# First raw-Bass version of the whole gated GNN: dense count matrix built on chip, five GRU steps pipelined over five engines, and a slow fallback branch

A Trainium2 kernel in raw Bass, reviewed for correctness before it was run.

## The reference

~~~python
import numpy as np
import jax
import jax.numpy as jnp
def _softmax(x, axis=-1):
    return jax.nn.softmax(x, axis=axis)
def _gelu(x):
    return jax.nn.gelu(x, approximate=True)
def _silu(x):
    return jax.nn.silu(x)
def _sigmoid(x):
    return jax.nn.sigmoid(x)
def _layernorm(x, axis=-1, eps=1e-05):
    m = jnp.mean(x, axis=axis, keepdims=True)
    v = jnp.var(x, axis=axis, keepdims=True)
    return (x - m) / jnp.sqrt(v + eps)
def _scatter_add(tgt, idx, src, axis=0):
    return tgt.at[idx].add(src)
def _segment_sum(src, seg, n):
    return jax.ops.segment_sum(src, seg, n)
kernel_name = 'mk_gnn_preln_d1_gnn_r32_934935'
def setup_inputs(seed: int=0):
    np.random.seed(seed)
    _w = jnp.asarray
    def _rec_inputs():
        import jax
        import jax.numpy as jnp
        _gk = jax.random.key(seed)
        x = -0.0003713 + 1 * jax.random.normal(jax.random.fold_in(_gk, 1), (3125, 128), jnp.float32)
        _s = jax.random.randint(jax.random.fold_in(_gk, 2), (50000,), 0, 3125, jnp.int32)
        _d = jax.random.randint(jax.random.fold_in(_gk, 3), (50000,), 0, 3125, jnp.int32)
        _loop = jnp.arange(3125, dtype=jnp.int32)
        src = jnp.concatenate([_s, _d, _loop])
        dst = jnp.concatenate([_d, _s, _loop])
        _o = jnp.argsort(dst, stable=True)
        src = src[_o]
        dst = dst[_o]
        return (x, src, dst)
    x, src, dst = _rec_inputs()
    def _L0_gnn_setup():
        import jax, jax.numpy as jnp
        import numpy as np
        N_NODES = 3125
        N_EDGES = 18750
        H = 128
        NUM_STEPS = 5
        key = jax.random.key(seed)
        ks = jax.random.split(key, 8)
        s = 0.05
        return {'x': jax.random.normal(ks[0], (N_NODES, H), dtype=jnp.float32), 'edge_index': jax.random.randint(ks[1], (2, N_EDGES), 0, N_NODES, dtype=jnp.int64), 'W_msg': jax.random.normal(ks[2], (H, H), dtype=jnp.float32) * s, 'b_msg': jax.random.normal(ks[3], (H,), dtype=jnp.float32) * s, 'W_ih': jax.random.normal(ks[4], (3 * H, H), dtype=jnp.float32) * s, 'W_hh': jax.random.normal(ks[5], (3 * H, H), dtype=jnp.float32) * s, 'b_ih': jax.random.normal(ks[6], (3 * H,), dtype=jnp.float32) * s, 'b_hh': jax.random.normal(ks[7], (3 * H,), dtype=jnp.float32) * s}
    _L0_gnn_all = _L0_gnn_setup()
    _L0_gnn_in = {k: v for k, v in _L0_gnn_all.items() if k in ('W_msg', 'b_msg', 'W_ih', 'W_hh', 'b_ih', 'b_hh')}
    del _L0_gnn_all
    return {'x': x, 'src': src, 'dst': dst, 'L0_gnn_W_msg': _L0_gnn_in['W_msg'], 'L0_gnn_b_msg': _L0_gnn_in['b_msg'], 'L0_gnn_W_ih': _L0_gnn_in['W_ih'], 'L0_gnn_W_hh': _L0_gnn_in['W_hh'], 'L0_gnn_b_ih': _L0_gnn_in['b_ih'], 'L0_gnn_b_hh': _L0_gnn_in['b_hh']}
def reference(x, src, dst, L0_gnn_W_msg, L0_gnn_b_msg, L0_gnn_W_ih, L0_gnn_W_hh, L0_gnn_b_ih, L0_gnn_b_hh):
    import jax
    import jax.numpy as jnp
    def _L0_gnn_ref(x, edge_index, W_msg, b_msg, W_ih, W_hh, b_ih, b_hh):
        import jax, jax.numpy as jnp
        import numpy as np
        N_NODES = 3125
        N_EDGES = 18750
        H = 128
        NUM_STEPS = 5
        num_nodes = x.shape[0]
        row, col = (edge_index[0], edge_index[1])
        def step(h, _):
            messages = h[col] @ W_msg.T + b_msg
            agg = jax.ops.segment_sum(messages, row, num_segments=num_nodes)
            gi = agg @ W_ih.T + b_ih
            gh = h @ W_hh.T + b_hh
            i_r, i_z, i_n = jnp.split(gi, 3, axis=-1)
            h_r, h_z, h_n = jnp.split(gh, 3, axis=-1)
            r = jax.nn.sigmoid(i_r + h_r)
            z = jax.nn.sigmoid(i_z + h_z)
            n = jnp.tanh(i_n + r * h_n)
            h_new = (1.0 - z) * n + z * h
            return (h_new, None)
        h, _ = jax.lax.scan(step, x, None, length=NUM_STEPS)
        return h
    edge_index = jnp.stack([src, dst])
    h = jnp.maximum(_layernorm(x, axis=-1), 0.0)
    x = x + _L0_gnn_ref(h, edge_index, L0_gnn_W_msg, L0_gnn_b_msg, L0_gnn_W_ih, L0_gnn_W_hh, L0_gnn_b_ih, L0_gnn_b_hh)
    return x
_drawn_inputs = setup_inputs
def setup_inputs(seed=0):
    import zlib
    import numpy as np
    out = dict(_drawn_inputs(seed))
    spreads = {}
    factors = {}
    for name, (base, spread) in spreads.items():
        noise = np.random.default_rng([zlib.crc32(name.encode()), seed]).standard_normal(out[name].shape)
        drawn = base * np.exp(spread * noise) if base else spread * noise
        out[name] = jnp.asarray(drawn.astype(out[name].dtype))
    for name, factor in factors.items():
        out[name] = (out[name] * factor).astype(out[name].dtype)
    return out
~~~

## The kernel

A first version; none has passed the check yet.

The kernel turns the sorted edge list into a dense 3125×3125 fp16 count matrix using one-hot matmuls over 256-edge windows. It keeps that matrix in SBUF, so each aggregation becomes a matmul of split fp16 messages against it. Five GRU steps run over seven 512-column tiles, with PE, ACT and DVE overlapped through hand-placed semaphores and the reset, candidate and update products issued in the order their consumers need them. A flag computed on chip selects a gather-based fallback if any window overflows.

~~~python
import concourse.bass as bass
from concourse import mybir
from contextlib import ExitStack
def gnn_gated_recurrent_kernel(nc, x, src, dst, W_msg, b_msg, W_ih, W_hh, b_ih, b_hh, out):
    f32, f16, i32 = mybir.dt.float32, mybir.dt.float16, mybir.dt.int32
    ALU, ACT, AX = mybir.AluOpType, mybir.ActivationFunctionType, mybir.AxisListType
    N, H = x.shape
    E = src.shape[0]
    STEPS = 5
    P = 128
    NCH = (N + P - 1) // P
    LASTP = N - (NCH - 1) * P
    TW = 512
    NT = (N + TW - 1) // TW
    TQ = TW // P
    RS = N + 1
    WIDTH = [min(TW, N - TW * j) for j in range(NT)]
    CHUNKS = [[(k, min(P, N - P * k)) for k in range(TQ * j, min(TQ * j + TQ, NCH))] for j in range(NT)]
    BLK = 5
    NB = N // BLK
    RH = 25
    RL = N // RH
    SW, LW = 128, RL + 1
    CAP = 256
    NS = CAP // P
    BG = 125
    NG = NB // BG
    SEG = 256
    NSMP = E // SEG
    BATCH = 5
    GRP = 25
    NGRP = NB // GRP
    BPG = GRP // BATCH
    DIV_MUL, DIV_SHIFT = 4195, 19
    assert N == NB * BLK == RH * RL and NB == NG * BG and BLK * RH == 125
    assert all((r * DIV_MUL) >> DIV_SHIFT == r // RL for r in range(N)) and N * DIV_MUL < 2 ** 24
    ET = E // 125
    assert ET * 125 == E and STEPS % 2 == 1
    adj_dram = nc.dram_tensor("adj_scratch", [N, N], f16).ap()
    counts_dram = adj_dram.rearrange("(b c) (h l) -> (c h) b l", c=BLK, l=RL)
    msg_dram = nc.dram_tensor("msg_scratch", [N, H], f32).ap()
    with ExitStack() as ctx:
        def sb(name, shape, dt):
            return ctx.enter_context(nc.sbuf_tensor(name, shape, dt))
        def sem(name):
            return ctx.enter_context(nc.semaphore(name))
        adj = sb("adj", [P, NCH * RS], f16)
        hT = sb("hT", [P, RS], f32)
        msgs = sb("msgs", [P, 2 * NCH * 2 * H], f16)
        work = sb("work", [P, 5, TW], f32)
        aggT, rS, zS, nS, tS = (work[:, i, :] for i in range(5))
        WmT = sb("WmT", [P, H], f32)
        WihT = sb("WihT", [P, 3, H], f32)
        WhhT = sb("WhhT", [P, 3, H], f32)
        ident = sb("ident", [P, P], f32)
        iota = sb("iota", [P, P], f16)
        ones = sb("ones", [1, P], f32)
        bmrow = sb("bmrow", [1, H], f32)
        bcol = sb("bcol", [P, 8], f32)
        brz = sb("brz", [P, 2], f32)
        bnd = sb("bnd", [P, 4], f32)
        bndi = bnd[:, :].bitcast(i32)
        flag = sb("flag", [1, 1], i32)
        g_idx = sb("g_idx", [P, 1], i32)
        small = sb("small", [P, 40], f32)
        invs = bnd[:, 3:4]
        early = adj[:, :].bitcast(f32)
        take = [0]
        def carve(n, dt=f32):
            a = early[:, take[0]:take[0] + n]
            take[0] += n
            return a if dt is f32 else a.bitcast(dt)
        xs = carve(NCH * H).rearrange("p (k f) -> p k f", f=H)
        wnat = carve(7 * H).rearrange("p (k f) -> p k f", f=H)
        bnst = carve(NCH * 6).rearrange("p (k s) -> p k s", s=6)
        bnmv = carve(NCH * 2).rearrange("p (k s) -> p k s", s=2)
        lnve, lnsd, lnrs, lnnm = (carve(NCH) for _ in range(4))
        smp_i = carve(NSMP, i32)
        smp_f = carve(NSMP)
        junk = carve(SEG * 2)
        seg_i = carve(NG * SEG, i32).rearrange("p (g e) -> p g e", g=NG)
        seg_f = carve(NG * SEG).rearrange("p (g e) -> p g e", g=NG)
        dst_i = carve(NG * CAP, i32).rearrange("p (g e) -> p g e", g=NG)
        src_i = carve(NG * CAP, i32).rearrange("p (g e) -> p g e", g=NG)
        cl_f = carve(NG * CAP).rearrange("p (g e) -> p g e", g=NG)
        rm_i = carve(NG * CAP, i32).rearrange("p (g e) -> p g e", g=NG)
        rh_i = carve(NG * CAP, i32).rearrange("p (g e) -> p g e", g=NG)
        sk_f = carve(NG * CAP).rearrange("p (g e) -> p g e", g=NG)
        sc_f = carve(NG * CAP).rearrange("p (g e) -> p g e", g=NG)
        lk_f = carve(NG * CAP).rearrange("p (g e) -> p g e", g=NG)
        blk_i = carve(NG, i32)
        off_i = carve(NG, i32)
        start_i = carve(NG, i32)
        blk_f, cnt_a, off_f, cnt_b, start_f = (small[:, 5 * i:5 * i + 5] for i in range(5))
        nlow, nhigh, nval, onecol, tot = (small[:, 25 + i:26 + i] for i in range(5))
        assert take[0] < (NCH - 1) * RS // 2
        keys = work[:, :, :].rearrange("p a b -> p (a b)").bitcast(f16)
        skey = keys[:, 0:NB * NS * 2]
        lkey = keys[:, NB * NS * 2:2 * NB * NS * 2]
        OHN = BATCH * NS
        oh_mem = [msgs[:, 2 * GRP * RL:], msgs[:, 2 * GRP * RL + OHN * (SW + LW):], adj[:, (NCH - 1) * RS:]]
        ohS = [m[:, 0:OHN * SW].rearrange("p (t j) -> p t j", t=OHN) for m in oh_mem]
        ohL = [m[:, OHN * SW:OHN * (SW + LW)].rearrange("p (t j) -> p t j", t=OHN) for m in oh_mem]
        stage = msgs[:, 0:2 * GRP * RL]
        g_iota = early[:, 0:N]
        g_one = early[:, N:2 * N]
        g_dst = early[:, 2 * N:2 * N + ET].bitcast(i32)
        g_srci = early[:, 2 * N + ET:2 * N + 2 * ET].bitcast(i32)
        g_src = early[:, 2 * N + 2 * ET:2 * N + 3 * ET]
        g_msg = early[:, 7 * ET + 2 * N:7 * ET + 2 * N + H]
        g_agg = early[:, 8 * ET + 2 * N:8 * ET + 3 * N]
        g_node = early[:, 8 * ET + 3 * N:8 * ET + 3 * N + NCH * H]
        ps = ctx.enter_context(nc.psum_tensor("ps", [P, 8, TW], f32))
        pflat = ps[:, :, :].rearrange("p b n -> p (b n)")
        psAgg = [ps[:, 0, :], ps[:, 1, :]]
        psR, psZ, psI, psH, psM = (ps[:, i, :] for i in range(2, 7))
        psX = ps[:, 7, :]
        blkps = [pflat[:, 2 * TW * i:2 * TW * (i + 1)].rearrange("p (b j) -> p b j", j=P) for i in range(3)]
        consts = sem("consts")
        x_padded = sem("x_padded")
        x_loaded = sem("x_loaded")
        w_loaded = sem("w_loaded")
        b_loaded = sem("b_loaded")
        smp_loaded = sem("smp_loaded")
        smp_conv = sem("smp_conv")
        smp_spread = sem("smp_spread")
        coarse_off = sem("coarse_off")
        seg_loaded = sem("seg_loaded")
        fine_off = sem("fine_off")
        win_loaded = sem("win_loaded")
        dv = sem("dv")
        ln_var = sem("ln_var")
        ln_sd = sem("ln_sd")
        ln_scale = sem("ln_scale")
        x_normed = sem("x_normed")
        xT_ready = sem("xT_ready")
        h0_ready = sem("h0_ready")
        wT_ready = sem("wT_ready")
        wT_copied = sem("wT_copied")
        wm_scaled = sem("wm_scaled")
        bm_ready = sem("bm_ready")
        keys_ready = sem("keys_ready")
        keyT_ready = sem("keyT_ready")
        keyT_copied = sem("keyT_copied")
        nval_ready = sem("nval_ready")
        nval_summed = sem("nval_summed")
        flag_ready = sem("flag_ready")
        onehots_ready = sem("onehots_ready")
        blocks_done = sem("blocks_done")
        counts_staged = sem("counts_staged")
        stage_written = sem("stage_written")
        adj_loaded = sem("adj_loaded")
        last_cleared = sem("last_cleared")
        agg_done = sem("agg_done")
        aggT_ready = sem("aggT_ready")
        r_summed = sem("r_summed")
        z_summed = sem("z_summed")
        n_summed = sem("n_summed")
        r_ready = sem("r_ready")
        z_ready = sem("z_ready")
        gated = sem("gated")
        n_arg = sem("n_arg")
        n_ready = sem("n_ready")
        h_minus_n = sem("h_minus_n")
        z_times = sem("z_times")
        h_ready = sem("h_ready")
        msg_done = sem("msg_done")
        msg_hi = sem("msg_hi")
        msg_lo = sem("msg_lo")
        x_again = sem("x_again")
        outT_done = sem("outT_done")
        out_added = sem("out_added")
        out_written = sem("out_written")
        g_consts = sem("g_consts")
        g_edges = sem("g_edges")
        g_conv = sem("g_conv")
        g_index = sem("g_index")
        g_node_ready = sem("g_node_ready")
        g_node_sum = sem("g_node_sum")
        g_node_written = sem("g_node_written")
        g_gathered = sem("g_gathered")
        g_onehot = sem("g_onehot")
        g_tile_done = sem("g_tile_done")
        g_copied = sem("g_copied")
        block = ctx.enter_context(nc.Block())
        def mpart(par, k, part):
            return par * (NCH * 2 * H) + (k * 2 + part) * H
        @block.sync
        def _(sp):
            ctx.enter_context(nc.allow_non_contiguous_dma(reason="samples and bias columns: a few hundred single elements"))
            sp.dma_start(smp_i[0:1, :], dst[0:NSMP * SEG].rearrange("(a n s) -> a n s", a=1, s=SEG)[:, :, SEG - 1]
                         ).then_inc(smp_loaded, 16)
            sp.dma_start(xs[:, 0:NCH - 1, :], x[0:(NCH - 1) * P, :].rearrange("(k p) f -> p k f", p=P)
                         ).then_inc(x_loaded, 16)
            sp.wait_ge(x_padded, 1)
            sp.dma_start(xs[0:LASTP, NCH - 1, :], x[(NCH - 1) * P:N, :]).then_inc(x_loaded, 16)
            sp.dma_start(wnat[:, 0, :], W_msg).then_inc(w_loaded, 16)
            sp.dma_start(wnat[:, 1:4, :], W_ih.rearrange("(g p) f -> p g f", p=P)).then_inc(w_loaded, 16)
            sp.dma_start(wnat[:, 4:7, :], W_hh.rearrange("(g p) f -> p g f", p=P)).then_inc(w_loaded, 16)
            sp.dma_start(bcol[:, 0:3], b_ih.rearrange("(g p) -> p g", p=P)).then_inc(b_loaded, 16)
            sp.dma_start(bcol[:, 3:6], b_hh.rearrange("(g p) -> p g", p=P)).then_inc(b_loaded, 16)
            sp.dma_start(bcol[:, 6:7], b_msg.rearrange("(p a) -> p a", a=1)).then_inc(b_loaded, 16)
            sp.wait_ge(flag_ready, 1)
            fast = sp.value_load(flag[0:1, 0:1], min_val=0, max_val=1)
            with sp.If(fast):
                def write_counts(g, first):
                    sp.wait_ge(counts_staged, BPG * (g + 1))
                    if not first:
                        sp.wait_ge(stage_written, 32 * g)
                    slot = stage[:, bass.ds((g % 2) * (GRP * RL), GRP * RL)].rearrange("p (b j) -> p b j", j=RL)
                    to = counts_dram[:, bass.ds(g * GRP, GRP), :]
                    sp.dma_start(to[0:120], slot[0:120]).then_inc(stage_written, 16)
                    sp.dma_start(to[120:125], slot[120:125]).then_inc(stage_written, 16)
                write_counts(0, True)
                with sp.Fori(1, NGRP) as g:
                    write_counts(g, False)
                sp.wait_ge(agg_done, NT * (STEPS - 1))
                xres = msgs[:, mpart(1, 0, 0):].bitcast(f32).rearrange("p (k f) -> p k f", f=H)
                sp.dma_start(xres[:, 0:NCH - 1, :], x[0:(NCH - 1) * P, :].rearrange("(k p) f -> p k f", p=P)
                             ).then_inc(x_again, 16)
                sp.dma_start(xres[0:LASTP, NCH - 1, :], x[(NCH - 1) * P:N, :]).then_inc(x_again, 16)
                for j in range(NT):
                    sp.wait_ge(out_added, j + 1)
                    k0, n = CHUNKS[j][0][0], len(CHUNKS[j])
                    if WIDTH[j] == TW:
                        sp.dma_start(out[TW * j:TW * (j + 1), :].rearrange("(k p) f -> p k f", p=P),
                                     xres[:, k0:k0 + n, :]).then_inc(out_written, 16)
                    else:
                        sp.dma_start(out[TW * j:N, :], xres[0:LASTP, k0, :]).then_inc(out_written, 16)
                sp.wait_ge(out_written, 16 * NT)
            with sp.Else():
                sp.dma_start(g_dst[0:125, :], dst.rearrange("(p t) -> p t", t=ET)).then_inc(g_edges, 16)
                sp.dma_start(g_srci[0:125, :], src.rearrange("(p t) -> p t", t=ET)).then_inc(g_edges, 16)
                node = g_node.rearrange("p (k f) -> p k f", f=H)
                with sp.Fori(0, STEPS) as s:
                    sp.wait_ge(g_node_ready, NT * (s + 1))
                    sp.dma_start(msg_dram[0:(NCH - 1) * P, :].rearrange("(k p) f -> p k f", p=P),
                                 node[:, 0:NCH - 1, :]).then_inc(g_node_written, 16)
                    sp.dma_start(msg_dram[(NCH - 1) * P:N, :], node[0:LASTP, NCH - 1, :]).then_inc(g_node_written, 16)
                sp.wait_ge(agg_done, STEPS * NT)
                sp.wait_ge(h_ready, STEPS * NT)
                sp.dma_start(node[:, 0:NCH - 1, :], x[0:(NCH - 1) * P, :].rearrange("(k p) f -> p k f", p=P)
                             ).then_inc(x_again, 16)
                sp.dma_start(node[0:LASTP, NCH - 1, :], x[(NCH - 1) * P:N, :]).then_inc(x_again, 16)
                sp.wait_ge(out_added, NT)
                sp.dma_start(out[0:(NCH - 1) * P, :].rearrange("(k p) f -> p k f", p=P),
                             node[:, 0:NCH - 1, :]).then_inc(out_written, 16)
                sp.dma_start(out[(NCH - 1) * P:N, :], node[0:LASTP, NCH - 1, :]).then_inc(out_written, 16)
                sp.wait_ge(out_written, 32)
        @block.gpsimd
        def _(pool):
            pool.iota(blk_i[0:BG, :], pattern=[[BLK * BG, NG]], base=0, channel_multiplier=BLK).then_inc(consts, 1)
            pool.memset(ident[:, :], 0.0).then_inc(consts, 1)
            pool.memset(ones[:, :], 1.0).then_inc(consts, 1)
            pool.wait_ge(consts, 3)
            pool.affine_select(out=ident[:, :], in_=ident[:, :], compare_op=ALU.not_equal, fill=1.0, base=0,
                               pattern=[[-1, P]], channel_multiplier=1).then_inc(consts, 1)
            pool.iota(iota[:, :], pattern=[[1, P]], base=0, channel_multiplier=0,
                      allow_small_or_imprecise_dtypes=True).then_inc(consts, 1)
            flat = [a.rearrange("(a b) -> a b", a=1) for a in (dst, src)]
            def gather(to, g, offsets, of, done):
                pool.indirect_dma_start(out=to[0:BG, g, :], out_offset=None, in_=flat[of],
                                        in_offset=bass.IndirectOffsetOnAxis(ap=offsets[0:BG, g:g + 1], axis=1)
                                        ).then_inc(done, 16)
            pool.wait_ge(coarse_off, 1)
            for g in range(NG):
                gather(seg_i, g, off_i, 0, seg_loaded)
            pool.wait_ge(fine_off, 1)
            for g in range(NG):
                gather(dst_i, g, start_i, 0, win_loaded)
                gather(src_i, g, start_i, 1, win_loaded)
            pool.wait_ge(flag_ready, 1)
            fast = pool.value_load(flag[0:1, 0:1], min_val=0, max_val=1)
            with pool.If(fast):
                def load_chunk(k, groups, rows):
                    pool.wait_ge(stage_written, 32 * groups)
                    pool.wait_ge(adj_loaded, 16 * k)
                    pool.dma_start(adj[0:rows, bass.ds(k * RS, N)], adj_dram[bass.ds(k * P, rows), :]
                                   ).then_inc(adj_loaded, 16)
                pool.wait_ge(keyT_copied, 2 * NG)
                pool.wait_ge(h0_ready, NT)
                with pool.Fori(0, NCH - 2) as k:
                    load_chunk(k, k + 2, P)
                load_chunk(NCH - 2, NGRP, P)
                pool.wait_ge(last_cleared, 1)
                load_chunk(NCH - 1, NGRP, LASTP)
            with pool.Else():
                pool.wait_ge(keyT_copied, 2 * NG)
                pool.wait_ge(h0_ready, NT)
                pool.iota(g_iota, pattern=[[1, N]], base=0, channel_multiplier=0,
                          allow_small_or_imprecise_dtypes=True).then_inc(g_consts, 1)
                pool.wait_ge(g_edges, 32)
                with pool.Fori(0, STEPS) as s:
                    pool.wait_ge(g_node_written, 32 * (s + 1))
                    with pool.Fori(0, ET) as t:
                        pool.wait_ge(g_index, s * ET + t + 1)
                        pool.indirect_dma_start(
                            out=g_msg[0:125, :], out_offset=None, in_=msg_dram,
                            in_offset=bass.IndirectOffsetOnAxis(ap=g_idx[0:125, :], axis=0)
                        ).then_inc(g_gathered, 16)
        @block.vector
        def _(v):
            chain = [0]
            def link(ins):
                chain[0] += 1
                ins.then_inc(dv, 1)
                v.wait_ge(dv, chain[0])
            nc.vector.memset(xs[0:P, NCH - 1, :], 0.0).then_inc(x_padded, 1)
            link(nc.vector.memset(small[:, :], 0.0))
            link(nc.vector.memset(onecol[:, :], 1.0))
            v.wait_ge(smp_loaded, 16)
            nc.vector.tensor_copy(smp_f[0:1, :], smp_i[0:1, :]).then_inc(smp_conv, 1)
            v.wait_ge(consts, 5)
            link(nc.vector.tensor_copy(blk_f[0:BG, :], blk_i[0:BG, :]))
            v.wait_ge(smp_spread, 1)
            for g in range(NG):
                link(nc.vector.tensor_scalar(junk[0:BG, 0:NSMP], psX[0:BG, 0:NSMP], blk_f[0:BG, g:g + 1], None,
                                             ALU.is_lt, op1=ALU.add, accum_out=cnt_a[0:BG, g:g + 1]))
            link(nc.vector.tensor_scalar(off_f[0:BG, :], cnt_a[0:BG, :], float(SEG), float(E - SEG), ALU.mult, ALU.min))
            nc.vector.tensor_copy(off_i[0:BG, :], off_f[0:BG, :]).then_inc(coarse_off, 1)
            v.wait_ge(x_loaded, 32)
            for k in range(NCH):
                nc.vector.bn_stats(bnst[:, k, :], xs[:, k, :]).then_inc(dv, 1)
            chain[0] += NCH
            v.wait_ge(dv, chain[0])
            for k in range(NCH):
                nc.vector.bn_aggr(bnmv[:, k, :], bnst[:, k, :]).then_inc(dv, 1)
            chain[0] += NCH
            v.wait_ge(dv, chain[0])
            nc.vector.tensor_scalar(lnve, bnmv[:, :, 1], 1e-5, None, ALU.add).then_inc(ln_var, 1)
            v.wait_ge(seg_loaded, 16 * NG)
            link(nc.vector.tensor_copy(seg_f[0:BG], seg_i[0:BG]))
            for g in range(NG):
                link(nc.vector.tensor_scalar(junk[0:BG, 0:SEG], seg_f[0:BG, g, :], blk_f[0:BG, g:g + 1], None,
                                             ALU.is_lt, op1=ALU.add, accum_out=cnt_b[0:BG, g:g + 1]))
            link(nc.vector.tensor_tensor(start_f[0:BG, :], off_f[0:BG, :], cnt_b[0:BG, :], ALU.add))
            nc.vector.tensor_scalar(start_i[0:BG, :], start_f[0:BG, :], float(E - CAP), None, ALU.min
                                    ).then_inc(fine_off, 1)
            v.wait_ge(ln_sd, 1)
            link(nc.vector.reciprocal(lnrs, lnsd))
            nc.vector.scalar_tensor_tensor(out=lnnm, in0=bnmv[:, :, 0], scalar=-1.0, in1=lnrs,
                                           op0=ALU.mult, op1=ALU.mult).then_inc(ln_scale, 1)
            v.wait_ge(w_loaded, 48)
            v.wait_ge(b_loaded, 48)
            link(nc.vector.tensor_reduce(bnd[:, 0:1], wnat[:, 0, :], AX.X, ALU.add, apply_absolute_value=True))
            link(nc.vector.tensor_scalar(bcol[:, 7:8].bitcast(i32), bcol[:, 6:7].bitcast(i32), 0x7FFFFFFF, None,
                                         ALU.bitwise_and))
            link(nc.vector.tensor_scalar(bnd[:, 1:2], bnd[:, 0:1], 12.0, 1e-30, ALU.mult, ALU.add))
            link(nc.vector.tensor_tensor(bnd[:, 0:1], bnd[:, 1:2], bcol[:, 7:8], ALU.add))
            link(nc.vector.tensor_scalar(bndi[:, 1:2], bndi[:, 0:1], 0x7F800000, None, ALU.bitwise_and))
            link(nc.vector.tensor_scalar(bndi[:, 2:3], bndi[:, 1:2], 0x7F800000, None, ALU.bitwise_xor))
            link(nc.vector.tensor_scalar(bnd[:, 2:3], bnd[:, 2:3], float(2 ** 13), None, ALU.mult))
            link(nc.vector.tensor_scalar(bnd[:, 3:4], bnd[:, 1:2], float(2 ** -14), None, ALU.mult))
            link(nc.vector.tensor_tensor(brz[:, :], bcol[:, 0:2], bcol[:, 3:5], ALU.add))
            link(nc.vector.tensor_scalar(bcol[:, 7:8], bcol[:, 6:7], bnd[:, 2:3], None, ALU.mult))
            nc.vector.tensor_scalar(wnat[:, 0, :], wnat[:, 0, :], bnd[:, 2:3], None, ALU.mult).then_inc(wm_scaled, 1)
            v.wait_ge(win_loaded, 32 * NG)
            link(nc.vector.tensor_tensor(cl_f[0:BG], dst_i[0:BG],
                                         blk_f[0:BG, :].rearrange("p (g o) -> p g o", o=1).broadcast_to([BG, NG, CAP]),
                                         ALU.subtract))
            link(nc.vector.tensor_scalar(rm_i[0:BG], src_i[0:BG], float(DIV_MUL), None, ALU.mult))
            link(nc.vector.tensor_scalar(rh_i[0:BG], rm_i[0:BG], DIV_SHIFT, None, ALU.logical_shift_right))
            link(nc.vector.scalar_tensor_tensor(out=sk_f[0:BG], in0=cl_f[0:BG], scalar=float(RH), in1=rh_i[0:BG],
                                                op0=ALU.mult, op1=ALU.add))
            link(nc.vector.tensor_scalar(sc_f[0:BG], sk_f[0:BG], -1.0, 255.0, ALU.max, ALU.min))
            nc.vector.scalar_tensor_tensor(out=lk_f[0:BG], in0=rh_i[0:BG], scalar=float(-RL), in1=src_i[0:BG],
                                           op0=ALU.mult, op1=ALU.add).then_inc(keys_ready, 1)
            link(nc.vector.tensor_scalar(seg_f[0:BG], cl_f[0:BG], float(BLK), None, ALU.is_lt, op1=ALU.add,
                                         accum_out=nlow[0:BG, :]))
            link(nc.vector.tensor_scalar(seg_f[0:BG], cl_f[0:BG], 0.0, None, ALU.is_lt, op1=ALU.add,
                                         accum_out=nhigh[0:BG, :]))
            nc.vector.tensor_tensor(nval[:, :], nlow[:, :], nhigh[:, :], ALU.subtract).then_inc(nval_ready, 1)
            v.wait_ge(wT_ready, 1)
            nc.vector.tensor_copy(WmT[:, :], ps[:, 0, 0:P]).then_inc(wT_copied, 1)
            nc.vector.tensor_copy(WihT[:, :, :], ps[:, 0, P:4 * P].rearrange("p (g f) -> p g f", g=3)).then_inc(wT_copied, 1)
            nc.vector.tensor_copy(WhhT[:, :, :], ps[:, 1, 0:3 * P].rearrange("p (g f) -> p g f", g=3)).then_inc(wT_copied, 1)
            nc.vector.tensor_copy(bmrow[:, :], ps[0:1, 1, 3 * P:4 * P]).then_inc(wT_copied, 1)
            for j in range(NT):
                v.wait_ge(xT_ready, j + 1)
                nc.vector.tensor_copy(hT[:, TW * j:TW * j + WIDTH[j]], ps[:, 2 + j % 2, 0:WIDTH[j]]).then_inc(h0_ready, 1)
            for i in range(2 * NG):
                g, key = i // 2, (skey, lkey)[i % 2]
                v.wait_ge(keyT_ready, i + 1)
                nc.vector.tensor_copy(
                    key.rearrange("p (b s d) -> p b s d", s=NS, d=2)[:, BG * g:BG * (g + 1)],
                    ps[:, 4 + i % 2, 0:NS * P].rearrange("p (s b d) -> p b s d", s=NS, d=1)[:, 0:BG]
                    .broadcast_to([P, BG, NS, 2])).then_inc(keyT_copied, 1)
            v.wait_ge(nval_summed, 1)
            nc.vector.tensor_scalar(flag[0:1, 0:1], psX[0:1, 0:1], float(E), None, ALU.is_equal).then_inc(flag_ready, 1)
            v.wait_ge(flag_ready, 1)
            fast = v.value_load(flag[0:1, 0:1], min_val=0, max_val=1)
            def gates(g, cols, w, hread=True):
                v.wait_ge(r_ready, g + 1)
                v.wait_ge(n_summed, g + 1)
                v.wait_ge(n_ready, g)
                nc.vector.scalar_tensor_tensor(out=tS[:, 0:w], in0=psH[:, 0:w], scalar=bcol[:, 5:6], in1=rS[:, 0:w],
                                               op0=ALU.add, op1=ALU.mult).then_inc(gated, 1)
                v.wait_ge(gated, g + 1)
                nc.vector.tensor_tensor(tS[:, 0:w], psI[:, 0:w], tS[:, 0:w], ALU.add).then_inc(n_arg, 1)
                v.wait_ge(n_ready, g + 1)
                h = hT[:, cols:cols + w]
                nc.vector.tensor_tensor(rS[:, 0:w], h, nS[:, 0:w], ALU.subtract).then_inc(h_minus_n, 1)
                v.wait_ge(h_minus_n, g + 1)
                v.wait_ge(z_ready, g + 1)
                nc.vector.tensor_tensor(rS[:, 0:w], rS[:, 0:w], zS[:, 0:w], ALU.mult).then_inc(z_times, 1)
                v.wait_ge(z_times, g + 1)
                nc.vector.tensor_tensor(h, rS[:, 0:w], nS[:, 0:w], ALU.add).then_inc(h_ready, 1)
            def lo_part(m, par, j):
                v.wait_ge(msg_hi, m + 1)
                rows, n, k0 = CHUNKS[j][-1][1], len(CHUNKS[j]), CHUNKS[j][0][0]
                tile = msgs[0:rows, mpart(par, k0, 0):mpart(par, k0 + n, 0)].rearrange("p (k a f) -> p k a f", a=2, f=H)
                nc.vector.tensor_tensor(tile[:, :, 1, :], psM[0:rows, 0:n * H].rearrange("p (k f) -> p k f", f=H),
                                        tile[:, :, 0, :], ALU.subtract).then_inc(msg_lo, 1)
            with v.If(fast):
                def onehots(q, b, kcol, prior):
                    if prior is not None:
                        v.wait_ge(blocks_done, prior)
                    for oh, key, w in ((ohS, skey, SW), (ohL, lkey, LW)):
                        k4 = key[:, bass.ds(kcol, OHN * 2)].rearrange("p (t o d) -> p t o d", o=1, d=2)
                        i4 = iota[:, 0:w].rearrange("p (o j d) -> p o j d", o=1, d=2)
                        shape = [P, OHN, w // 2, 2]
                        nc.vector.tensor_tensor(oh[b % 3].rearrange("p t (j d) -> p t j d", d=2),
                                                k4.broadcast_to(shape), i4.broadcast_to(shape), ALU.is_equal
                                                ).then_inc(onehots_ready, 1)
                PRIOR = [2, 2, 5, 3, 3]
                for b in range(BPG):
                    onehots(b, b, b * OHN * 2, b - 2 if b >= 3 else None)
                with v.Fori(1, NGRP) as g:
                    for b in range(BPG):
                        onehots(None, b, g * (GRP * NS * 2) + b * OHN * 2, g * BPG + (b - PRIOR[b] + 1))
                v.wait_ge(blocks_done, NGRP * BPG)
                nc.vector.memset(adj[0:P, (NCH - 1) * RS:NCH * RS], 0.0).then_inc(last_cleared, 1)
                v.wait_ge(stage_written, 32 * NGRP)
                link(nc.vector.memset(msgs[0:P, mpart(0, NCH - 1, 0):mpart(0, NCH - 1, 2)], 0.0))
                link(nc.vector.memset(msgs[0:P, mpart(1, NCH - 1, 0):mpart(1, NCH - 1, 2)], 0.0))
                for j in range(NT - 2):
                    lo_part(j, 0, j)
                def step(s, par, last):
                    nxt, g0 = 1 - par, s * NT
                    lo_part(g0 + NT - 2, par, NT - 2)
                    lo_part(g0 + NT - 1, par, NT - 1)
                    for j in range(NT):
                        gates(g0 + j, TW * j, WIDTH[j])
                        if not last and 1 <= j < NT - 1:
                            lo_part(g0 + NT + j - 1, nxt, j - 1)
                        if last and j >= 1:
                            add_x(j - 1)
                    if last:
                        add_x(NT - 1)
                xres = msgs[:, mpart(1, 0, 0):].bitcast(f32).rearrange("p (k f) -> p k f", f=H)
                def add_x(j):
                    v.wait_ge(outT_done, j + 1)
                    if j == 0:
                        v.wait_ge(x_again, 32)
                    rows, n, k0 = CHUNKS[j][-1][1], len(CHUNKS[j]), CHUNKS[j][0][0]
                    nc.vector.tensor_tensor(xres[0:rows, k0:k0 + n, :],
                                            psM[0:rows, 0:n * H].rearrange("p (k f) -> p k f", f=H),
                                            xres[0:rows, k0:k0 + n, :], ALU.add).then_inc(out_added, 1)
                with v.Fori(0, STEPS - 1, 2) as s:
                    step(s, 0, False)
                    step(s + 1, 1, False)
                step(STEPS - 1, 0, True)
            with v.Else():
                v.wait_ge(g_edges, 32)
                nc.vector.tensor_copy(g_src[0:125, :], g_srci[0:125, :]).then_inc(g_conv, 1)
                v.wait_ge(g_conv, 1)
                v.wait_ge(g_consts, 1)
                node = g_node.rearrange("p (k f) -> p k f", f=H)
                with v.Fori(0, STEPS) as s:
                    for j in range(NT):
                        rows, n, k0 = CHUNKS[j][-1][1], len(CHUNKS[j]), CHUNKS[j][0][0]
                        v.wait_ge(g_node_sum, s * NT + j + 1)
                        v.wait_ge(g_node_written, 32 * s)
                        nc.vector.tensor_copy(node[0:rows, k0:k0 + n, :],
                                              psM[0:rows, 0:n * H].rearrange("p (k f) -> p k f", f=H)
                                              ).then_inc(g_node_ready, 1)
                    with v.Fori(0, ET) as t:
                        v.wait_ge(g_tile_done, s * ET + t)
                        nc.vector.tensor_copy(g_idx[0:125, :], g_dst[0:125, bass.ds(t, 1)]).then_inc(g_index, 1)
                        nc.vector.tensor_scalar(g_one[0:125, :], g_iota[0:125, :], g_src[0:125, bass.ds(t, 1)], None,
                                                ALU.is_equal).then_inc(g_onehot, 1)
                    v.wait_ge(agg_done, NT * (s + 1))
                    for j in range(NT):
                        nc.vector.tensor_scalar(g_agg[:, TW * j:TW * j + WIDTH[j]], ps[:, j, 0:WIDTH[j]], invs, None,
                                                ALU.mult).then_inc(g_copied, 1)
                    for j in range(NT):
                        gates(s * NT + j, TW * j, WIDTH[j])
                v.wait_ge(x_again, 32)
                for j in range(NT):
                    rows, n, k0 = CHUNKS[j][-1][1], len(CHUNKS[j]), CHUNKS[j][0][0]
                    v.wait_ge(outT_done, j + 1)
                    nc.vector.tensor_tensor(node[0:rows, k0:k0 + n, :],
                                            psM[0:rows, 0:n * H].rearrange("p (k f) -> p k f", f=H),
                                            node[0:rows, k0:k0 + n, :], ALU.add).then_inc(out_added, 1)
        @block.scalar
        def _(act):
            act.wait_ge(ln_var, 1)
            nc.scalar.activation(lnsd, lnve, ACT.Sqrt).then_inc(ln_sd, 1)
            act.wait_ge(ln_scale, 1)
            for k in range(NCH):
                nc.scalar.activation(xs[:, k, :], xs[:, k, :], ACT.Relu, bias=lnnm[:, k:k + 1],
                                     scale=lnrs[:, k:k + 1]).then_inc(x_normed, 1)
            act.wait_ge(flag_ready, 1)
            fast = act.value_load(flag[0:1, 0:1], min_val=0, max_val=1)
            def gates(g, w):
                act.wait_ge(r_summed, g + 1)
                act.wait_ge(h_ready, g)
                nc.scalar.activation(rS[:, 0:w], psR[:, 0:w], ACT.Sigmoid, bias=brz[:, 0:1]).then_inc(r_ready, 1)
                act.wait_ge(z_summed, g + 1)
                nc.scalar.activation(zS[:, 0:w], psZ[:, 0:w], ACT.Sigmoid, bias=brz[:, 1:2]).then_inc(z_ready, 1)
                act.wait_ge(n_arg, g + 1)
                nc.scalar.activation(nS[:, 0:w], tS[:, 0:w], ACT.Tanh, bias=bcol[:, 2:3]).then_inc(n_ready, 1)
            with act.If(fast):
                def stage_batch(b, col, ready, free):
                    act.wait_ge(blocks_done, ready)
                    if free is not None:
                        act.wait_ge(stage_written, free)
                    nc.scalar.activation(stage[0:125, bass.ds(col, BATCH * RL)].rearrange("p (b j) -> p b j", j=RL),
                                         blkps[b % 3][0:125, 0:BATCH, 0:RL], ACT.Copy).then_inc(counts_staged, 1)
                for b in range(BPG):
                    stage_batch(b, b * BATCH * RL, b + 1, None)
                with act.Fori(1, NGRP) as g:
                    for b in range(BPG):
                        stage_batch(b, (g % 2) * (GRP * RL) + b * BATCH * RL, g * BPG + b + 1,
                                    32 * (g - 1) if b == 0 else None)
                def evac(g, j):
                    act.wait_ge(agg_done, g + 1)
                    act.wait_ge(n_summed, g)
                    nc.scalar.activation(aggT[:, 0:WIDTH[j]], psAgg[j % 2][:, 0:WIDTH[j]], ACT.Identity, scale=invs
                                         ).then_inc(aggT_ready, 1)
                def hi_part(m, par, j):
                    act.wait_ge(msg_done, m + 1)
                    rows, n, k0 = CHUNKS[j][-1][1], len(CHUNKS[j]), CHUNKS[j][0][0]
                    tile = msgs[0:rows, mpart(par, k0, 0):mpart(par, k0 + n, 0)].rearrange("p (k a f) -> p k a f", a=2, f=H)
                    nc.scalar.activation(tile[:, :, 0, :], psM[0:rows, 0:n * H].rearrange("p (k f) -> p k f", f=H),
                                         ACT.Copy).then_inc(msg_hi, 1)
                act.wait_ge(stage_written, 32 * NGRP)
                for j in range(NT - 2):
                    hi_part(j, 0, j)
                def step(s, par, last):
                    nxt, g0 = 1 - par, s * NT
                    hi_part(g0 + NT - 2, par, NT - 2)
                    hi_part(g0 + NT - 1, par, NT - 1)
                    evac(g0, 0)
                    for j in range(NT):
                        if j < NT - 1:
                            evac(g0 + j + 1, j + 1)
                        gates(g0 + j, WIDTH[j])
                        if not last and 1 <= j < NT - 1:
                            hi_part(g0 + NT + j - 1, nxt, j - 1)
                with act.Fori(0, STEPS - 1, 2) as s:
                    step(s, 0, False)
                    step(s + 1, 1, False)
                step(STEPS - 1, 0, True)
            with act.Else():
                with act.Fori(0, STEPS) as s:
                    for j in range(NT):
                        gates(s * NT + j, WIDTH[j])
        @block.tensor
        def _(pe):
            pe.wait_ge(smp_conv, 1)
            pe.wait_ge(consts, 5)
            nc.tensor.matmul(psX[0:BG, 0:NSMP], ones[0:1, 0:BG], smp_f[0:1, :], start=True, stop=True
                             ).then_inc(smp_spread, 1)
            pe.wait_ge(wm_scaled, 1)
            for i in range(7):
                nc.tensor.transpose(ps[:, i // 4, (i % 4) * P:(i % 4 + 1) * P], wnat[:, i, :], ident[:, :])
            nc.tensor.matmul(ps[0:1, 1, 3 * P:4 * P], bcol[:, 7:8], ident[:, :], start=True, stop=True
                             ).then_inc(wT_ready, 1)
            for j in range(NT):
                pe.wait_ge(x_normed, CHUNKS[j][-1][0] + 1)
                if j >= 2:
                    pe.wait_ge(h0_ready, j - 1)
                for k, rows in CHUNKS[j]:
                    last = nc.tensor.transpose(ps[:, 2 + j % 2, (k % TQ) * P:(k % TQ) * P + rows], xs[0:rows, k, :],
                                               ident[0:rows, 0:rows])
                last.then_inc(xT_ready, 1)
            pe.wait_ge(keys_ready, 1)
            for i in range(2 * NG):
                g, key = i // 2, (sc_f, lk_f)[i % 2]
                if i >= 2:
                    pe.wait_ge(keyT_copied, i - 1)
                for s in range(NS):
                    last = nc.tensor.transpose(ps[:, 4 + i % 2, s * P:s * P + BG], key[0:BG, g, s * P:(s + 1) * P],
                                               ident[0:BG, 0:BG])
                last.then_inc(keyT_ready, 1)
            pe.wait_ge(nval_ready, 1)
            nc.tensor.matmul(psX[0:1, 0:1], nval[0:BG, :], onecol[0:BG, :], start=True, stop=True
                             ).then_inc(nval_summed, 1)
            pe.wait_ge(wT_copied, 4)
            pe.wait_ge(h0_ready, NT)
            pe.wait_ge(keyT_copied, 2 * NG)
            pe.wait_ge(flag_ready, 1)
            fast = pe.value_load(flag[0:1, 0:1], min_val=0, max_val=1)
            def node_product(j):
                for k, rows in CHUNKS[j]:
                    to = psM[0:rows, (k % TQ) * H:(k % TQ + 1) * H]
                    nc.tensor.matmul(to, hT[:, P * k:P * k + rows], WmT[:, :], start=True, stop=False)
                    last = nc.tensor.matmul(to, ones[0:1, 0:rows], bmrow[0:1, :], start=False, stop=True)
                return last
            def gru_products(g, j, src_agg):
                w = WIDTH[j]
                h = hT[:, TW * j:TW * j + w]
                pe.wait_ge(r_ready, g)
                nc.tensor.matmul(psR[:, 0:w], WhhT[:, 0, :], h, start=True, stop=False)
                nc.tensor.matmul(psR[:, 0:w], WihT[:, 0, :], src_agg, start=False, stop=True).then_inc(r_summed, 1)
                pe.wait_ge(n_arg, g)
                nc.tensor.matmul(psH[:, 0:w], WhhT[:, 2, :], h, start=True, stop=True)
                nc.tensor.matmul(psI[:, 0:w], WihT[:, 2, :], src_agg, start=True, stop=True).then_inc(n_summed, 1)
                pe.wait_ge(z_ready, g)
                nc.tensor.matmul(psZ[:, 0:w], WhhT[:, 1, :], h, start=True, stop=False)
                nc.tensor.matmul(psZ[:, 0:w], WihT[:, 1, :], src_agg, start=False, stop=True).then_inc(z_summed, 1)
            def out_transpose(j):
                for k, rows in CHUNKS[j]:
                    last = nc.tensor.transpose(psM[0:rows, (k % TQ) * H:(k % TQ + 1) * H], hT[:, P * k:P * k + rows],
                                               ident[:, :])
                last.then_inc(outT_done, 1)
            with pe.If(fast):
                def count_blocks(b, ready, free):
                    pe.wait_ge(onehots_ready, ready)
                    if free is not None:
                        pe.wait_ge(counts_staged, free)
                    for i in range(BATCH):
                        for s in range(NS):
                            last = nc.tensor.matmul(blkps[b % 3][:, i, 0:RL], ohS[b % 3][:, i * NS + s, :],
                                                    ohL[b % 3][:, i * NS + s, 0:RL], start=(s == 0), stop=(s == NS - 1))
                    last.then_inc(blocks_done, 1)
                PRIOR = [2, 2, 5, 3, 3]
                for b in range(BPG):
                    count_blocks(b, 2 * (b + 1), b - 2 if b >= 3 else None)
                with pe.Fori(1, NGRP) as g:
                    for b in range(BPG):
                        count_blocks(b, g * (2 * BPG) + 2 * (b + 1), g * BPG + (b - PRIOR[b] + 1))
                def messages(m, j):
                    pe.wait_ge(msg_hi, m)
                    pe.wait_ge(msg_lo, m)
                    node_product(j).then_inc(msg_done, 1)
                def aggregate(j, par, g, k0, k1, first):
                    w = WIDTH[j]
                    for k in range(k0, k1):
                        if first and k % TQ == 0:
                            pe.wait_ge(msg_lo, g + k // TQ + 1)
                        for part in range(2):
                            last = nc.tensor.matmul(psAgg[j % 2][:, 0:w], msgs[:, mpart(par, k, part):mpart(par, k, part) + H],
                                                    adj[:, k * RS + TW * j:k * RS + TW * j + w],
                                                    start=(k == 0 and part == 0), stop=(k == NCH - 1 and part == 1))
                    if k1 == NCH:
                        last.then_inc(agg_done, 1)
                pe.wait_ge(counts_staged, NGRP * BPG)
                for j in range(NT - 2):
                    messages(j, j)
                pe.wait_ge(adj_loaded, 16 * NCH)
                def step(s, par, last):
                    g0 = s * NT
                    K0 = TQ * (NT - 2)
                    pe.wait_ge(aggT_ready, g0)
                    aggregate(0, par, g0, 0, K0, True)
                    pe.wait_ge(h_ready, g0)
                    messages(g0 + NT - 2, NT - 2)
                    messages(g0 + NT - 1, NT - 1)
                    aggregate(0, par, g0, K0, NCH, True)
                    for j in range(NT):
                        if j < NT - 1:
                            if j >= 1:
                                pe.wait_ge(aggT_ready, g0 + j)
                            aggregate(j + 1, par, g0, 0, NCH, False)
                        pe.wait_ge(aggT_ready, g0 + j + 1)
                        gru_products(g0 + j, j, aggT[:, 0:WIDTH[j]])
                        if 1 <= j < NT - 1:
                            pe.wait_ge(h_ready, g0 + j)
                            if last:
                                if j >= 2:
                                    pe.wait_ge(out_added, j - 1)
                                out_transpose(j - 1)
                            else:
                                messages(g0 + NT + j - 1, j - 1)
                with pe.Fori(0, STEPS - 1, 2) as s:
                    step(s, 0, False)
                    step(s + 1, 1, False)
                step(STEPS - 1, 0, True)
                for j in range(NT - 2, NT):
                    pe.wait_ge(h_ready, NT * (STEPS - 1) + j + 1)
                    pe.wait_ge(out_added, j)
                    out_transpose(j)
            with pe.Else():
                with pe.Fori(0, STEPS) as s:
                    pe.wait_ge(h_ready, s * NT)
                    for j in range(NT):
                        pe.wait_ge(g_node_ready, s * NT + j)
                        node_product(j).then_inc(g_node_sum, 1)
                    pe.wait_ge(g_node_ready, s * NT + NT)
                    def edges(t, first, final):
                        pe.wait_ge(g_gathered, 16 * (s * ET + t + 1))
                        pe.wait_ge(g_onehot, s * ET + t + 1)
                        for j in range(NT):
                            last = nc.tensor.matmul(ps[:, j, 0:WIDTH[j]], g_msg[0:125, :],
                                                    g_one[0:125, TW * j:TW * j + WIDTH[j]], start=first, stop=final,
                                                    skip_group_check=True)
                            if final:
                                last.then_inc(agg_done, 1)
                        return last
                    edges(0, True, False).then_inc(g_tile_done, 1)
                    with pe.Fori(1, ET - 1) as t:
                        edges(t, False, False).then_inc(g_tile_done, 1)
                    edges(ET - 1, False, True)
                    pe.sem_inc(g_tile_done, 1)
                    pe.wait_ge(g_copied, NT * (s + 1))
                    for j in range(NT):
                        gru_products(s * NT + j, j, g_agg[:, TW * j:TW * j + WIDTH[j]])
                pe.wait_ge(h_ready, STEPS * NT)
                for j in range(NT):
                    if j >= 1:
                        pe.wait_ge(out_added, j)
                    out_transpose(j)
_INS = ['x', 'src', 'dst', 'L0_gnn_W_msg', 'L0_gnn_b_msg', 'L0_gnn_W_ih', 'L0_gnn_W_hh', 'L0_gnn_b_ih', 'L0_gnn_b_hh']
_OUTS = [((3125, 128), 'float32')]
def kernel(**inputs):
    import numpy as _np
    import concourse.bacc as _bacc
    from concourse import mybir as _mybir
    from concourse.bass_utils import run_bass_kernel_spmd as _run
    nc = _bacc.Bacc("TRN2", target_bir_lowering=False, num_devices=1)
    arrays, args = {}, []
    for name in _INS:
        a = _np.ascontiguousarray(inputs[name])
        arrays[f"in_{name}_dram"] = a
        args.append(nc.dram_tensor(f"in_{name}_dram", a.shape, _mybir.dt.from_np(a.dtype), kind="ExternalInput").ap())
    for i, (shape, dtype) in enumerate(_OUTS):
        dt = _mybir.dt.from_np(_np.dtype(dtype))
        args.append(nc.dram_tensor(f"out_{i}_dram", shape, dt, kind="ExternalOutput").ap())
    gnn_gated_recurrent_kernel(nc, *args)
    r = _run(nc, [arrays], core_ids=[0])
    got = tuple(r.results[0][f"out_{i}_dram"] for i in range(len(_OUTS)))
    return got[0]
~~~

## The check

The check is the build for the chip, then a run in the instruction-level simulator with its race detector on. The run must end, and the outputs must be finite and agree with the reference within bounds. The ways it can end:

A. it passes
B. a data race: two accesses to the same memory (SBUF, PSUM or DRAM) that nothing orders, a PSUM bank conflict among them
C. a semaphore race: a wait that different increments can meet, or an increment or clear that is not ordered with a wait and can change what the wait sees
D. deadlock or hang: instructions wait on each other for ever, whether the build finds the cycle, the simulator stops, or the run times out
E. NaN or inf turns up in an output or on the way
F. wrong values: finite, but they differ from the reference by more than the check allows
G. a read of memory that was never written or still holds another tile's data, or an access out of bounds
H. the build refuses the kernel: no space, an operand or instruction that the hardware rules do not allow, or a check of the builder such as low-precision accumulation
I. the chip stops the program with an error

## The review, before the run

**Sizes.** N=3125, E=103125, NCH=25, LASTP=53, NT=7, NB=625, NG=5, NGRP=25. SBUF comes to about 210,250 bytes per partition against roughly 212,992 usable. The carved `early` area ends at 18,527 words, below 37,512. The three one-hot sets (2540 fp16 each) fit behind `stage` and in the last adjacency chunk.

**Setup.** DVE steps are chained through `dv`. `x_loaded` 32, `w_loaded` 48, `b_loaded` 48, `seg_loaded` 80 and `win_loaded` 160 match the DMAs issued. Weight, h0 and key copies out of banks 0–5 are awaited by PE before the count blocks. Safe.

**Window search.** A block holds about 165 edges with sigma near 13, so CAP=256 is ample and the flag should be 1. Negative keys clamp to -1, and keys 125–127 land in rows nobody reads. Safe.

**Count pipeline.** Sets run 0,1,2,0,1 in each group, so reuse distances are 2,2,5,3,3, which equals `PRIOR`. `onehots_ready` rises by 2 per batch and `blocks_done` and `counts_staged` reach 125. Stage slot g%2 is guarded by `32 * (g - 1)`. Chunk k needs groups up to index k+1, and `k + 2` groups are awaited. Adjacency loads over `early` follow `flag_ready`, `h0_ready` and `keyT_copied`. Safe.

**Messages.** `psM` is rewritten only after `msg_hi` and `msg_lo` reach m. Message buffers alternate by parity. Rows 53–127 of chunk 24 are zeroed in both message buffers and in `adj`. SP loads the residual x into the parity-1 buffer after `agg_done` 28, when step 3 has finished with it. Safe.

**GRU gate buffers.**
- `rS` and `zS` are rewritten only after `h_ready` g.
- `tS` waits on `n_ready` g.
- `psR`, `psH`/`psI` and `psZ` wait on `r_ready`, `n_arg` and `z_ready`.
- The hT update follows `z_ready` g+1, hence follows the z product.

These are closed.

**aggT: least trust.** It is one buffer, `work[:, 0, :]`. ACT writes it in `evac`; PE reads it as `src_agg` three times per tile, in the order R, I, Z. The last reader is `nc.tensor.matmul(psZ[:, 0:w], WihT[:, 1, :], src_agg, start=False, stop=True).then_inc(z_summed, 1)`. It is issued after the psI matmul that increments `n_summed`.

The guard in `evac(g, j)` is `act.wait_ge(agg_done, g + 1)` and `act.wait_ge(n_summed, g)`. Take step 0, with ACT at j=0 calling `evac(1, 1)`:
- `agg_done` ≥ 2 is met by `aggregate(1, ...)`, which PE issues before `gru_products(0, ...)`.
- `n_summed` ≥ 1 is met when tile 0's psI product ends.
- PE still has two psZ matmuls for tile 0, the second reading `aggT`. ACT may already be overwriting it with tile 1.

Other possible ordering does not help:
- ACT waits for `z_summed` inside `gates(g0 + j, ...)`, but program order puts `evac(g0 + j + 1, j + 1)` before it. The previous `gates` call covers only tile j-1.
- PE's `pe.wait_ge(z_ready, g)` is satisfied by that same previous gate, so it does not hold ACT back.
- `aggT_ready` orders the write before later reads, not after the earlier one.

The read and write are therefore unordered for six tile hand-offs in each step. The step boundary is safe, because `gates` of tile 6 waits on its `z_summed` before the next `evac`. Waiting on `z_summed` ≥ g would close the gap. Timing does not hide it either: a full fp32 WhhT matmul runs before the racing read, so the update gate could see the next tile's aggregate.

**Deadlock.** Tracing PE, ACT and DVE through one step and the last step's `out_transpose`/`add_x` chain finds no cycle. `out_added` and `outT_done` counts agree.

**Numerics.** Scaled messages stay below 2^15. The hi plus lo split carries about 22 bits, and counts are exact in fp16.

Chances: A 2%, B 90%, C 1%, D 1%, E 0.5%, F 2.5%, G 1%, H 1.5%, I 0.5%.

Forecast: B

## The result

The version failed with a data race.

~~~text
RaceCondition: Single-core race (core 0)
WRITE(work) without proper synchronization with prior op READ(work) which is PE instruction #1461, but this WRITE is only synchronized with PE instructions through #1459.
Prior Instruction I-2148 :  PE Matmult out=[dt.float32@ps_set+1536:[[4096, 128], [1, 512]]] in=[dt.float32@work_set:[[2560, 128], [1, 512]], dt.float32@WihT_set+128:[[384, 128], [1, 128]]] start_tensor_calc=False stop_tensor_calc=True tile_size=(128, 128) tile_position=(0, 0)  update:S[z_summed]++1
Current Instruction I-1347 : ACT Activation wait:S[n_summed]>=R[Activation_tmp_1338] out=[dt.float32@work_set:[[2560, 128], [1, 512]]] in=[dt.float32@ps_set+512:[[4096, 128], [1, 512]], 0, dt.float32@bnd_set+3:[[4, 128], [1, 1]], 0] func=ActivationFunctionType.Identity  update:S[aggT_ready]++1
~~~

## The repair

A later version passed the same check. Against the failing version:

~~~diff
--- before.py
+++ after.py
@@ -182,6 +182,8 @@
         g_onehot = sem("g_onehot")
         g_tile_done = sem("g_tile_done")
         g_copied = sem("g_copied")
+        pool_turn = sem("pool_turn")
+        sp_turn = sem("sp_turn")
         block = ctx.enter_context(nc.Block())
         def mpart(par, k, part):
             return par * (NCH * 2 * H) + (k * 2 + part) * H
@@ -205,8 +207,10 @@
             with sp.If(fast):
                 def write_counts(g, first):
                     sp.wait_ge(counts_staged, BPG * (g + 1))
+                    sp.sem_inc(sp_turn, 1)
                     if not first:
                         sp.wait_ge(stage_written, 32 * g)
+                        sp.sem_inc(sp_turn, 1)
                     slot = stage[:, bass.ds((g % 2) * (GRP * RL), GRP * RL)].rearrange("p (b j) -> p b j", j=RL)
                     to = counts_dram[:, bass.ds(g * GRP, GRP), :]
                     sp.dma_start(to[0:120], slot[0:120]).then_inc(stage_written, 16)
@@ -234,6 +238,7 @@
                 node = g_node.rearrange("p (k f) -> p k f", f=H)
                 with sp.Fori(0, STEPS) as s:
                     sp.wait_ge(g_node_ready, NT * (s + 1))
+                    sp.sem_inc(sp_turn, 1)
                     sp.dma_start(msg_dram[0:(NCH - 1) * P, :].rearrange("(k p) f -> p k f", p=P),
                                  node[:, 0:NCH - 1, :]).then_inc(g_node_written, 16)
                     sp.dma_start(msg_dram[(NCH - 1) * P:N, :], node[0:LASTP, NCH - 1, :]).then_inc(g_node_written, 16)
@@ -292,8 +297,10 @@
                 pool.wait_ge(g_edges, 32)
                 with pool.Fori(0, STEPS) as s:
                     pool.wait_ge(g_node_written, 32 * (s + 1))
+                    pool.sem_inc(pool_turn, 1)
                     with pool.Fori(0, ET) as t:
                         pool.wait_ge(g_index, s * ET + t + 1)
+                        pool.sem_inc(pool_turn, 1)
                         pool.indirect_dma_start(
                             out=g_msg[0:125, :], out_offset=None, in_=msg_dram,
                             in_offset=bass.IndirectOffsetOnAxis(ap=g_idx[0:125, :], axis=0)
@@ -525,7 +532,7 @@
                                     32 * (g - 1) if b == 0 else None)
                 def evac(g, j):
                     act.wait_ge(agg_done, g + 1)
-                    act.wait_ge(n_summed, g)
+                    act.wait_ge(z_summed, g)
                     nc.scalar.activation(aggT[:, 0:WIDTH[j]], psAgg[j % 2][:, 0:WIDTH[j]], ACT.Identity, scale=invs
                                          ).then_inc(aggT_ready, 1)
                 def hi_part(m, par, j):
~~~

## Which parts matter

Each of these was run through the same check:

- only the part of the repair at lines 185 to 185 (from `block = ctx.enter_context(nc.Block())`) of the failing version: failed with a data race, as before
- only the part of the repair at lines 528 to 528 (from `act.wait_ge(n_summed, g)`) of the failing version: passed the check

## Why

**The buffer.** `aggT` is a single slot, `work[:, 0, :]`, shared by all tiles. ACT fills it in `evac`. PE reads it as `src_agg` in `gru_products` three times per tile, in the order psR, psI, psZ. The increments sit at different points of that sequence: `r_summed` after the psR pair, `n_summed` on the psI product, `z_summed` on the second psZ product. The last read of `aggT` is therefore the one that raises `z_summed`.

**The faulty line.** In `evac` the guard against overwriting is `act.wait_ge(n_summed, g)`. It waits for the second of three reads and leaves out the third.

**Order of events.** The first hand-off of step 0 has g0 = 0 and j = 0.
- PE issues `aggregate(1, ...)`, which raises `agg_done` to 2, and then `gru_products(0, ...)`.
- ACT is at `evac(g0 + j + 1, j + 1)`, that is `evac(1, 1)`. It needs `agg_done` ≥ 2 and `n_summed` ≥ 1.
- Both hold once the psI product ends. PE still has the `WhhT` and `WihT` products into psZ to run, and the latter reads `aggT`.
- ACT waits for `z_summed` only inside `gates(g0 + j, WIDTH[j])`, which comes after this `evac` in its program.

No chain from the psZ read to the ACT write exists.

**Matching the message.** The prior op writes `ps_set+1536`, which is bank 3, psZ. It reads `work_set` and `WihT_set+128`, which is `WihT[:, 1, :]`, and updates `z_summed`. The current op waits on `n_summed`, reads `ps_set+512`, which is `psAgg[1]`, with `bnd_set+3`, which is `invs`. So it is an `evac` with odd j. The gap from #1459 to #1461 fits the two psZ matmuls that follow the psI product. The numbers also point to one trip. Counting PE matmuls and transposes from 1, each loop trip included, 55 come before the count blocks, 1250 in them, 40 in the first five message tiles, and 110 in step 0 before `gru_products(0, ...)`. That puts tile 0's psI product at #1459 and its second psZ product at #1461, so the write is `evac(1, 1)` of step 0, the hand-off traced above.

**The repair.** The line `act.wait_ge(z_summed, g)` is the cure, and the run with that line alone passed the check. `z_summed` rises once per tile on the final reader, so a value of g means tiles 0 to g−1 have finished all three reads. The earlier reads are covered because PE completes matmuls in program order (the Trainium skill, "TensorE: Matmul & The Clock Gate"). This is a true ordering edge, not a way of quieting the checker.

It adds no cycle. `evac(g0 + j + 1, j + 1)` now needs PE to finish `gru_products(g0 + j, ...)`. The waits of those products are on `aggT_ready` from the earlier `evac`, and on `r_ready`, `n_arg` and `z_ready` from earlier tiles, and the run with this line alone ended. The price is that in six evacuations per step ACT must now wait for the two psZ matmuls as well.

**Lines with no part in it.** The declarations of `pool_turn` and `sp_turn`, run alone, failed as before. The `sp.sem_inc(sp_turn, 1)` and `pool.sem_inc(pool_turn, 1)` lines were not run on their own, but the `z_summed` line passes without them. Nothing shown waits on either semaphore, and what they were meant to do is not shown.

**Not settled.** The failing run stopped at the race report, so whether its outputs would also have missed the bounds was not run. The report names an `evac`, which exists only in the fast branch, so the failing run took that branch; which branch the passing runs took is not printed.

## On a chip

It could do harm on a chip: ACT may overwrite `aggT` with the next tile's aggregate while PE is still to read it or is reading it, which would give a wrong update gate for some columns, and nothing in the kernel would detect it. This rests on the code and on the Trainium skill's "Trainium Architecture — The Big Picture", which says that engines run independently unless a semaphore orders them. No chip run is shown, so how often it would strike is unknown.

## The review in hindsight

The review was right in letter, line and cure. The deciding step was listing the three reads of `aggT` in issue order and comparing the last one with the semaphore in the guard: "It is issued after the psI matmul that increments `n_summed`." It then checked the other edges that might have helped. It set the position of `evac` before `gates` in ACT's program, and found that `z_ready` and `aggT_ready` order other things. It named `z_summed` ≥ g as the missing wait, which is the line that later passed alone.

It counted six hand-offs per step and excluded the step boundary correctly, since the last tile's `gates` waits on its own `z_summed` first.

One sentence went further than its evidence. "Timing does not hide it either" was given without any duration for the fp32 matmul or the ACT write. The forecast did not need it, because the checker looks for an ordering edge, not for an overlap in time.

## What to carry to other kernels

When a single buffer has several readers on one engine, find the last one in issue order and check that what the overwriting engine waits on, directly or through another engine, covers the completion of this reader. Check too that its completion covers the earlier readers: it does for PE matmuls, which complete in program order, but not always for DMAs issued from one engine. A semaphore raised by an earlier reader in the same sequence looks right, and its counts balance, yet by itself it leaves the later reads unprotected. Check also where the overwriter's own wait on the right semaphore stands in its program: a wait that comes after the write does not protect it.
